# A change to a kernel

A Trainium2 kernel in raw Bass. Each change is traced through the code before it is run; then its result is given, and at the end why.

## The inputs

The reference program's inputs, by name, type and shape:

~~~text
x: float32 [8, 128, 256]
ctx_2048: float32 [8, 128, 256]
L0_xattn_wq: float32 [256, 2048]
L0_xattn_wk: float32 [256, 512]
L0_xattn_wv: float32 [256, 512]
L0_xattn_wo: float32 [2048, 256]
L0_xattn_wk_ctx: float32 [256, 512]
L0_xattn_wv_ctx: float32 [256, 512]
L0_xattn_q_norm_w: float32 [128]
L0_xattn_k_norm_w: float32 [128]
L0_ffn_gate: float32 [8, 256]
L0_ffn_expert_bias: float32 [8]
L0_ffn_w1: float32 [8, 128, 256]
L0_ffn_w2: float32 [8, 256, 128]
L0_ffn_w3: float32 [8, 128, 256]
L0_ffn_shared_w1: float32 [128, 256]
L0_ffn_shared_w2: float32 [256, 128]
L0_ffn_shared_w3: float32 [128, 256]
~~~

## The kernel

This version passes the check below. Parts that the changes do not touch are left out, as marked.

~~~python
from contextlib import ExitStack
import concourse.bass as bass
from concourse import mybir
ALU = mybir.AluOpType
ACT = mybir.ActivationFunctionType
AX_X = mybir.AxisListType.X
F32 = mybir.dt.float32
BF16 = mybir.dt.bfloat16
FP16 = mybir.dt.float16
P = 128
ROPE_THETA = 10000.0
LN_EPS = 1e-5
# ... lines 13 to 28 left out
def ahead_of(b, g, n, last):
    if g + n < 4:
        return b, g + n
    return None if last else (b + 1, g + n - 4)
def xattn_moe_kernel(nc, x, ctx, wq, wk, wv, wo, wk_ctx, wv_ctx, q_norm_w, k_norm_w,
# ... lines 34 to 36 left out
    H = wq.shape[1] // P
    G = wk.shape[1] // P
    R = H // G
    E, HID, _ = w1.shape
    TOP_K = 2
    GW = R * P
# ... lines 43 to 46 left out
    with ExitStack() as stack:
        def sb(name, shape, dt=F32):
            return stack.enter_context(nc.sbuf_tensor(name, shape, dt))
        def sem(name):
            return stack.enter_context(nc.semaphore(name))
        x_all = sb("x_all", [P, B, D])
        xn2_all = sb("xn2_all", [P, B, D])
        wq32 = sb("wq32", [P, DC, H * P])
# ... lines 55 to 58 left out
        wq_hi = sb("wq_hi", [P, DC, H * P], FP16)
        wq_lo = sb("wq_lo", [P, DC, H * P], FP16)
# ... lines 61 to 64 left out
        wo_hi = sb("wo_hi", [P, H, D], FP16)
        wo_lo = sb("wo_lo", [P, H, D], FP16)
# ... lines 67 to 81 left out
        power = sb("power", [P, R])
        eps_q = sb("eps_q", [P, R])
# ... lines 84 to 114 left out
        q_ss = sb("q_ss", [P, G, R])
        q_me = sb("q_me", [P, G, R])
        q_r = sb("q_r", [P, G, R])
# ... lines 118 to 137 left out
        nmax = sb("nmax", [P, R])
        nbias = sb("nbias", [P, R])
        den = sb("den", [P, R])
        rden = sb("rden", [P, R])
        probs = sb("probs", [P, R, 2 * P])
# ... lines 143 to 185 left out
        sc_ps = stack.enter_context(nc.psum_tensor("sc_ps", [P, R, 2 * P], F32))
# ... lines 187 to 241 left out
        kc_norm = sem("kc_norm")
# ... lines 243 to 249 left out
        k_t12 = sem("k_t12")
        k_added = sem("k_added")
        k_norm = sem("k_norm")
        k_turned = sem("k_turned")
        k_high = sem("k_high")
        k_ready = sem("k_ready")
        vc_proj = sem("vc_proj")
        vc_high = sem("vc_high")
        vc_ready = sem("vc_ready")
        v_proj = sem("v_proj")
        v_high = sem("v_high")
        v_ready = sem("v_ready")
        q_proj = sem("q_proj")
        q_sq = sem("q_sq")
        q_mean = sem("q_mean")
        q_root = sem("q_root")
        q_t12 = sem("q_t12")
        q_added = sem("q_added")
        q_turned = sem("q_turned")
        q_high = sem("q_high")
        q_ready = sem("q_ready")
        s_done = sem("s_done")
        s_max = sem("s_max")
        s_bias = sem("s_bias")
        s_exp_half = sem("s_exp_half")
# ... lines 275 to 280 stand in the diff
        pv_done = sem("pv_done")
        o_high = sem("o_high")
        o_ready = sem("o_ready")
        wo_done = sem("wo_done")
        x1_ready = sem("x1_ready")
        l2_stat = sem("l2_stat")
        l2_aggr = sem("l2_aggr")
        l2_var = sem("l2_var")
        l2_rstd = sem("l2_rstd")
        l2_done = sem("l2_done")
        t_sh2 = sem("t_sh2")
        t_sh13 = sem("t_sh13")
        r_sh2 = sem("r_sh2")
        r_sh13 = sem("r_sh13")
        n_turned = [sem(f"n_turned{i}") for i in range(B // 2)]
        n_ready = [sem(f"n_ready{i}") for i in range(B // 2)]
        g_logit = sem("g_logit")
        g_exp = sem("g_exp")
        g_step = sem("g_step")
        sh_up = sem("sh_up")
        sh_silu = sem("sh_silu")
        sh_hid = sem("sh_hid")
        e_scaled = sem("e_scaled")
        e_scaled2 = sem("e_scaled2")
        e_scaled3 = sem("e_scaled3")
        g_weight = sem("g_weight")
        d_xbT = [sem(f"d_xbT{i}") for i in range(NX)]
        e_up = sem("e_up")
        e_silu = sem("e_silu")
        e_hid = sem("e_hid")
        e_down = sem("e_down")
        y_down = sem("y_down")
        y_added = sem("y_added")
        def flat(ap):
            return ap.rearrange("p a b -> p (a b)")
        sc_a, sc_b = flat(sc_ps[:, 0:2, :]), flat(sc_ps[:, 2:4, :])
        up_pairs = ((sc_a, pt_ps[:, 0, :]), (sc_b, pt_ps[:, 1, :]))
        def up_banks(k):
            return up_pairs[k % 2]
# ... lines 320 to 327 stand in the diff
            n, e = k // E, k % E
            return (xb[k % NB][:, :, t, :], xn2_all[:, n * TT + t, :].rearrange("p (c d) -> p c d", c=DC),
                    weight[:, n * TT + t, e:e + 1])
        block = stack.enter_context(nc.Block())
        quarter_heads = H // 4
        own_wo = slice(2 * quarter_heads, H)
        def parts(w):
            return w.rearrange("(c p) n -> p c n", p=P)
        @block.sync
        def _(sp):
            xt = x.rearrange("b l d -> l b d")
            sp.dma_start(x_all[:, 0:1, :], xt[:, 0:1, :]).then_inc(d_x0, 16)
            sp.dma_start(ctx_b[:], ctx[0, :, :]).then_inc(d_ctx, 16)
            sp.dma_start(wkc[:], parts(wk_ctx)).then_inc(d_wkc, 16)
            sp.dma_start(wk32[:], parts(wk)).then_inc(d_wk, 16)
            sp.dma_start(cos_sb[:], cos).then_inc(d_tab, 16)
            sp.dma_start(sin_sb[:], sin_signed).then_inc(d_tab, 16)
            sp.dma_start(qw_sb[:], q_norm_w.partition_broadcast(P)).then_inc(d_tab, 16)
            sp.dma_start(kw_sb[:], k_norm_w.partition_broadcast(P)).then_inc(d_tab, 16)
            sp.dma_start(kw_col[:], k_norm_w.unsqueeze(1)).then_inc(d_kw, 16)
            for g in range(G):
                cols = slice(g * GW, (g + 1) * GW)
                sp.dma_start(wq32[:, :, cols], parts(wq)[:, :, cols]).then_inc(d_wq[g], 16)
                if g == 1:
                    sp.dma_start(wvc[:], parts(wv_ctx)).then_inc(d_wvc, 16)
# ... lines 353 to 411 left out
        def _(act):
            def copy(out_, in_, scale=1.0):
                return nc.scalar.activation(out_, in_, ACT.Copy, scale=scale)
            act.wait_ge(c_zero, 1)
            copy(warm[:], scale_x[:])
            def split_high(src, dst):
                copy(dst, src, W_SCALE).then_inc(w_hi, 1)
            def ln_high(nb):
# ... lines 420 to 424 left out
                copy(x_hi, xs[:]).then_inc(ln_hi, 1)
            def in_copies(nb):
                act.wait_ge(in_turned, nb + 1)
                copy(xT[:].rearrange("p a c t -> p (a c t)"), turn[:, 0:256].bitcast(FP16)).then_inc(xT_ready, 1)
                copy(flat(cT[:]), turn[:, 256:512], CW).then_inc(cT_ready, 1)
            def ctx_high(nb):
                act.wait_ge(d_ctx, 16 * (nb + 1))
                act.wait_ge(vc_proj, nb)
                seen(act, d_cT, 16 * (nb - 1))
                copy(c16[:, 0], ctx_b[:], C_SCALE).then_inc(c_high, 1)
            def wc_split(i):
# ... lines 436 to 439 left out
                copy(dst, src[:], W_SCALE).then_inc(wc_high, 1)
# ... lines 441 to 447 left out
            def kc_squares(nb):
                seen(act, kc_mean, nb)
                squares(turn, kc_ss, kc_junk, kc_proj, nb + 1, float(P) ** -0.5, kc_sq)
# ... lines 451 to 457 left out
            def q_copy(b, g):
                act.wait_ge(q_turned, G * b + g + 1)
                copy(qT_hi[:], turn[:], Q_SCALE / XW).then_inc(q_high, 1)
            def kc_scale(nb):
                act.wait_ge(kc_root, nb + 1)
                seen(act, kc_turned, nb)
                for g in range(G):
                    cols = slice(g * P, (g + 1) * P)
                    last = copy(kc_n[:, cols], turn[:, cols], kc_r[:, g:g + 1])
                last.then_inc(kc_norm, 1)
            def kc_copy(nb):
                act.wait_ge(kc_turned, nb + 1)
                copy(kT_hi[:, :, 0, :], turn[:].rearrange("p (g t) -> p g t", g=G), kw_scaled[:]).then_inc(kc_high, 1)
            def k_copy(nb):
                act.wait_ge(k_turned, nb + 1)
                copy(kT_hi[:, :, 1, :], proj[0][:].rearrange("p (g t) -> p g t", g=G), K_SCALE).then_inc(k_high, 1)
            def vc_copy(b):
                act.wait_ge(vc_proj, b + 1)
                seen(act, pv_done, G * b)
                copy(v_hi[:, 0, :], proj[1][:], V_SCALE / CW).then_inc(vc_high, 1)
            def v_copy(b):
                act.wait_ge(v_proj, b + 1)
                seen(act, pv_done, G * b)
                copy(v_hi[:, 1, :], turn[:], V_SCALE / XW).then_inc(v_high, 1)
            def exps(b, g, between=()):
                u = G * b + g
                act.wait_ge(s_bias, u + 1)
                seen(act, p_turned, u)
                for h in range(R):
                    if h == R // 2:
                        for step in between:
                            step(b + 1)
                    last = nc.scalar.activation(probs[:, h, :], sc_ps[:, h, :], ACT.Exp, bias=nbias[:, h:h + 1],
                                                scale=q_r[:, g, h:h + 1], accum_out=den[:, h:h + 1])
# ... lines 492 to 497 stand in the diff
                    copy(pT_hi[:, a, :], pt_ps[:, a, :], P_SCALE).then_inc(p_high, 1)
            def o_copy(u, g):
                act.wait_ge(pv_done, u + 1)
                copy(oT_hi[:, g, :], o_ps[:], O_SCALE / (P_SCALE * V_SCALE)).then_inc(o_high, 1)
            def wo_split(i):
                act.wait_ge(*((d_wo, 16) if i < 2 else (wo_scaled, 1)))
                heads = slice(i * quarter_heads, (i + 1) * quarter_heads)
                copy(wo_hi[:, heads, :], wo32[:, heads, :], W_SCALE if i < 2 else 1.0).then_inc(wo_high, 1)
            def xn_copy(i):
                act.wait_ge(n_turned[i], 1)
                copy(xn2T[:, :, i * 2 * P:(i + 1) * 2 * P],
                     xn2_banks[i].rearrange("p (c t) -> p c t", c=DC)).then_inc(n_ready[i], 1)
            ln_high(0)
            in_copies(0)
            act.wait_ge(d_wk, 16)
            split_high(wk32[:], wk_hi[:])
            act.wait_ge(d_wq[0], 16)
            split_high(wq32[:, :, 0:GW], wq_hi[:, :, 0:GW])
            wc_split(0)
            kc_squares(0)
            act.wait_ge(d_wq[1], 16)
            split_high(wq32[:, :, GW:2 * GW], wq_hi[:, :, GW:2 * GW])
            act.wait_ge(d_kw, 16)
            copy(kw_scaled[:], kw_col[:], K_SCALE).then_inc(c_kw, 1)
            kc_scale(0)
            k_squares(0)
            act.wait_ge(c_kw, 1)
            kc_copy(0)
            act.wait_ge(d_wq[2], 16)
            split_high(wq32[:, :, 2 * GW:3 * GW], wq_hi[:, :, 2 * GW:3 * GW])
            q_squares(0, 0)
            k_copy(0)
            q_copy(0, 0)
            act.wait_ge(d_wq[3], 16)
            split_high(wq32[:, :, 3 * GW:4 * GW], wq_hi[:, :, 3 * GW:4 * GW])
            q_squares(0, 1)
            act.wait_ge(d_wv, 16)
            split_high(wv32[:], wv_hi[:])
            wc_split(1)
# ... lines 537 to 555 stand in the diff
                        v_copy(b)
# ... lines 557 to 573 stand in the diff
                    if first and g == 2:
                        wo_split(2)
            row(0, True, False)
            with act.Fori(1, B - 1) as b:
                row(b, False, False)
            row(B - 1, False, True)
            def turned(dst, bank, made, signal, blocks="p e c n -> p (e c n)"):
                act.wait_ge(made, 1)
                copy(dst.rearrange(blocks), bank).then_inc(signal, 1)
            def gate_exp(n):
                act.wait_ge(g_logit, n + 1)
                nc.scalar.activation(flat(r_exp[:, n * TT:(n + 1) * TT, :]), gate_ps[n], ACT.Exp,
                                     scale=-1.0).then_inc(g_exp, 1)
            def e_scale(k):
                act.wait_ge(g_weight, k // E + 1)
                if k >= NB:
                    token_turned(act, k - NB)
                dst, src, w = tile_of(k, 0)
                copy(dst, src, w).then_inc(e_scaled3, 1)
            def e_act(k):
                act.wait_ge(e_up, k + 1)
                if k >= 2:
                    act.wait_ge(e_hid, k - 1)
                nc.scalar.activation(silu_e[:, k % 2, :], up_banks(k)[0], ACT.Silu).then_inc(e_silu, 1)
            o_copy(G * B - 2, G - 2)
            gate_exp(0)
# ... lines 600 to 622 left out
        def _(pool):
# ... lines 624 to 665 left out
            def kc_roots(nb):
                seen(pool, kc_norm, nb)
                inv_rms(kc_ss[:], kc_me[:], kc_r[:], eps_kc, kc_sq, kc_mean, kc_root, nb + 1)
# ... lines 669 to 678 left out
            def q_roots(b, g):
                u = G * b + g
                seen(pool, s_exp, u - 3)
                inv_rms(q_ss[:, g, :], q_me[:, g, :], q_r[:, g, :], eps_q, q_sq, q_mean, q_root, u + 1)
# ... lines 683 to 686 left out
                nc.gpsimd.tensor_tensor(q_rot[:], q_t1[:], q_t2[:], ALU.add).then_inc(q_added, 1)
            ln_root(0)
            ln_low(0)
            pool.wait_ge(d_tab, 64)
            HW = P // 2
            for w, c, s in ((kw_sb, k_cos, k_sin), (qw_sb, q_cos, q_sin)):
                nc.gpsimd.tensor_tensor(c[:], cos_sb[:], w[:], ALU.mult)
                nc.gpsimd.tensor_tensor(s[:, 0:HW], sin_sb[:, 0:HW], w[:, HW:P], ALU.mult)
                nc.gpsimd.tensor_tensor(s[:, HW:P], sin_sb[:, HW:P], w[:, 0:HW], ALU.mult).then_inc(c_tab, 1)
            kc_roots(0)
            k_roots(0)
            k_scale(0)
            q_add(0, 0)
            q_roots(0, 0)
            q_add(0, 1)
            q_roots(0, 1)
            nc.gpsimd.memset(lower[:], 1.0).then_inc(c_low0, 1)
            pool.wait_ge(c_low0, 1)
            nc.gpsimd.affine_select(out=lower[:], in_=lower[:], compare_op=ALU.is_gt, fill=0.0, base=0,
                                    pattern=[[1, E], [-1, E]], channel_multiplier=0).then_inc(c_low, 1)
            def row(b, first, last, cast=None):
                for g in range(G):
                    if g == 1 and not last:
                        ln_low(b + 1)
                    if (g in (0, 3) or first) and ahead_of(b, g, 2, last):
# ... lines 712 to 724 stand in the diff
                        l2_root(b - 1)
# ... lines 726 to 732 stand in the diff
                                                scale_w[:].unsqueeze(2).broadcast_to([P, H // 2, D]),
                                                ALU.mult).then_inc(wo_scaled, 1)
                    if first and g == 3:
                        pool.wait_ge(wo_high, 4)
                        nc.gpsimd.tensor_tensor(wo_lo[:, own_wo, :], wo32[:, own_wo, :], wo_hi[:, own_wo, :],
                                                ALU.subtract).then_inc(wo_low2, 1)
                    if cast:
                        for i in cast_slots[g]:
                            cast(i)
            row(0, True, False)
            cast_slots = ((0,), (1,), (), (2, 3))
            quarter = E // 4
            w2_32 = w1_32[:].rearrange("p e (c h) -> p e c h", c=DC)
            def cast_to(dst, src, loaded, signal):
                def quarter_cast(i):
                    if i == 0:
                        pool.wait_ge(loaded, 16)
                    e = slice(i * quarter, (i + 1) * quarter)
                    nc.gpsimd.tensor_copy(dst[:, e], src[:, e]).then_inc(signal, 1)
                return quarter_cast
            row(1, False, False, cast_to(w1_b, w1_32, d_w1, w1_cast))
            row(2, False, False, cast_to(w3_b, w1_32, d_w3, w3_cast))
            row(3, False, False, cast_to(w2_b, w2_32, d_w2, w2_cast))
            with pool.Fori(4, B - 1) as b:
                row(b, False, False)
# ... lines 758 to 775 left out
        def _(dve):
# ... lines 777 to 802 left out
            def ctx_low(nb):
                dve.wait_ge(c_high, nb)
                low(c16[:, 1], ctx_b[:], C_SCALE, c16[:, 0]).then_inc(c_low16, 1)
# ... lines 806 to 817 left out
            def q_low(b, g):
                dve.wait_ge(q_high, G * b + g + 1)
                low(qT_lo[:], turn[:], Q_SCALE / XW, qT_hi[:]).then_inc(q_ready, 1)
            def vc_low(b):
                dve.wait_ge(vc_high, b + 1)
                low(v_lo[:, 0, :], proj[1][:], V_SCALE / CW, v_hi[:, 0, :]).then_inc(vc_ready, 1)
# ... lines 824 to 831 left out
                heads = slice(i * quarter_heads, (i + 1) * quarter_heads)
                low(wo_lo[:, heads, :], wo32[:, heads, :], W_SCALE, wo_hi[:, heads, :]).then_inc(wo_low, 1)
            def k_turn(nb):
                dve.wait_ge(k_proj, nb + 1)
                seen(dve, k_added, nb)
                rotate(proj[1], k_t1, k_t2, k_cos, k_sin, k_t12)
            def k_add(nb):
                dve.wait_ge(k_t12, nb + 1)
                seen(dve, k_norm, nb)
                nc.vector.tensor_tensor(k_sum[:], k_t1[:], k_t2[:], ALU.add).then_inc(k_added, 1)
            def q_turn(b, g):
                u = G * b + g
                dve.wait_ge(q_proj, u + 1)
                seen(dve, q_added, u)
                rotate(proj[g % 2], q_t1, q_t2, q_cos, q_sin, q_t12)
            def scores_max(b, g):
                u = G * b + g
                dve.wait_ge(s_done, u + 1)
                nc.vector.tensor_reduce(nmax[:], sc_ps[:], AX_X, ALU.max, negate=True).then_inc(s_max, 1)
                dve.wait_ge(s_max, u + 1)
                dve.wait_ge(q_root, u + 1)
                seen(dve, s_exp, u)
                nc.vector.tensor_tensor(nbias[:], nmax[:], q_r[:, g, :], ALU.mult).then_inc(s_bias, 1)
            def normalise(b, g):
                u = G * b + g
# ... lines 857 to 863 stand in the diff
                for a in range(2):
                    dve.wait_ge(p_high, 2 * u + 1 + a)
                    low(pT_lo[:, a, :], pt_ps[:, a, :], P_SCALE, pT_hi[:, a, :]).then_inc(p_ready, 1)
            def residual(b):
                dve.wait_ge(wo_done, b + 1)
                nc.vector.scalar_tensor_tensor(out=x_all[:, b, :], in0=proj[0][:, 0:D],
                                               scalar=1.0 / (O_SCALE * W_SCALE), in1=x_all[:, b, :], op0=ALU.mult, op1=ALU.add).then_inc(x1_ready, 1)
                dve.wait_ge(d_x, 16)
                dve.wait_ge(x1_ready, b + 1)
                nc.vector.bn_stats(ln2_st[:], x_all[:, b, :]).then_inc(l2_stat, 1)
                dve.wait_ge(d_x, 16)
                dve.wait_ge(l2_stat, b + 1)
                nc.vector.bn_aggr(ln2_mv[:], ln2_st[:]).then_inc(l2_aggr, 1)
            def second_norm(b):
                dve.wait_ge(l2_rstd, b + 1)
                nc.vector.tensor_scalar(xn2_all[:, b, :], x_all[:, b, :], ln2_mv[:, 0:1], ln2_rs[:, 0:1],
                                        ALU.subtract, ALU.mult).then_inc(l2_done, 1)
            def xn_copy(i):
                dve.wait_ge(n_turned[i], 1)
                nc.vector.tensor_copy(xn2T[:, :, i * 2 * P:(i + 1) * 2 * P],
                                      xn2_banks[i].rearrange("p (c t) -> p c t", c=DC)).then_inc(n_ready[i], 1)
            ln_stats(0)
            dve.wait_ge(ln_stat, 1)
            ln_gather(0)
            ln_scale(0)
            split_low(wk32[:], wk_hi[:], wk_lo[:], 1)
            split_low(wq32[:, :, 0:GW], wq_hi[:, :, 0:GW], wq_lo[:, :, 0:GW], 2)
            wc_split(0)
            dve.wait_ge(c_tab, 2)
            k_turn(0)
            k_add(0)
            split_low(wq32[:, :, GW:2 * GW], wq_hi[:, :, GW:2 * GW], wq_lo[:, :, GW:2 * GW], 3)
            q_turn(0, 0)
            dve.wait_ge(c_kw, 1)
            kc_low(0)
            split_low(wq32[:, :, 2 * GW:3 * GW], wq_hi[:, :, 2 * GW:3 * GW], wq_lo[:, :, 2 * GW:3 * GW], 4)
            k_low(0)
            q_low(0, 0)
            q_turn(0, 1)
            split_low(wq32[:, :, 3 * GW:4 * GW], wq_hi[:, :, 3 * GW:4 * GW], wq_lo[:, :, 3 * GW:4 * GW], 5)
            dve.wait_ge(d_x, 16)
            def row(b, first, last):
                for g in range(G):
                    u = G * b + g
                    if g == 1 and first:
                        ln_scale(b + 1)
                    scores_max(b, g)
                    if g == 3 and first:
# ... lines 912 to 923 stand in the diff
                        q_turn(*ahead_of(b, g, 2, last))
                    if g == 0 and not last:
                        ln_stats(b + 1)
                        dve.wait_ge(ln_stat, b + 2)
                    if g == 2 and last:
                        xn_copy(0)
                    if g == 3 and not last:
                        kc_low(b + 1)
                        k_low(b + 1)
                    normalise(b, g)
                    if g == 3 and first:
                        wo_split(1)
                    if g == 2 and not last:
                        k_turn(b + 1)
                    if g == 0 and not last:
                        ln_gather(b + 1)
                    if g == 1 and not first:
                        residual(b - 1)
                    if g == 1 and first:
# ... lines 943 to 956 stand in the diff
            row(B - 1, False, True)
            steps = [0]
            def then_wait(ins):
                steps[0] += 1
                ins.then_inc(g_step, 1)
                dve.wait_ge(g_step, steps[0])
            def router(n, part):
                ts = slice(n * TT, (n + 1) * TT)
                if part == 0:
                    dve.wait_ge(g_exp, n + 1)
                    then_wait(nc.vector.tensor_scalar(r_den[:, ts], r_exp[:, ts], 1.0, None, ALU.add))
                    then_wait(nc.vector.reciprocal(score[:, ts], r_den[:, ts]))
                    then_wait(nc.vector.tensor_tensor(key[:, ts], score[:, ts],
                                                      bias_sb[:].unsqueeze(1).broadcast_to([P, TT, E]), ALU.add))
                if part == 1:
                    rival = key[:, ts].unsqueeze(2).broadcast_to([P, TT, E, E])
                    own = key[:, ts].unsqueeze(3).broadcast_to([P, TT, E, E])
                    nc.vector.tensor_tensor(tied[:, ts], rival, own, ALU.is_equal)
                    then_wait(nc.vector.tensor_tensor(ahead[:, ts], rival, own, ALU.is_gt))
                if part == 2:
                    then_wait(nc.vector.tensor_tensor(tied[:, ts], tied[:, ts],
                                                      lower[:].unsqueeze(1).broadcast_to([P, TT, E, E]), ALU.mult))
                    then_wait(nc.vector.tensor_tensor(ahead[:, ts], ahead[:, ts], tied[:, ts], ALU.add))
                if part == 3:
                    then_wait(nc.vector.tensor_reduce(rank[:, ts], ahead[:, ts], AX_X, ALU.add))
# ... lines 982 to 999 left out
            p_low(G * B - 1)
# ... lines 1001 to 1034 left out
        def _(pe):
# ... lines 1036 to 1043 left out
            def project_ctx(b, bank, w, hi, lo, signal):
                if isinstance(b, int) and b == 0:
                    terms = ((cT, w),)
                else:
                    terms = ((cT_hi, hi), (cT_hi, lo), (cT_lo, hi))
                for i, (a, w) in enumerate(terms):
                    for c in range(DC):
                        last = nc.tensor.matmul(bank[:], a[:, c, :], w[:, c, :], start=(i == 0 and c == 0),
                                                stop=(i == len(terms) - 1 and c == DC - 1))
                last.then_inc(signal, 1)
            def turn_inputs():
                pe.wait_ge(ln_lo, 1)
                pe.wait_ge(ln_hi, 1)
                pe.wait_ge(d_ctx, 16)
                x16 = turn[:, 0:256].bitcast(FP16)
                for a, src in enumerate((x_hi, x_lo)):
                    for c in range(DC):
                        nc.tensor.transpose(x16[:, (a * DC + c) * P:(a * DC + c + 1) * P],
                                            src[:, c * P:(c + 1) * P], ident16[:])
                for c in range(DC):
                    last = nc.tensor.transpose(turn[:, 256 + c * P:256 + (c + 1) * P], ctx_b[:, c * P:(c + 1) * P],
                                               ident[:])
                last.then_inc(in_turned, 1)
            def kc(nb):
                if isinstance(nb, int) and nb == 0:
# ... lines 1069 to 1075 stand in the diff
                if isinstance(nb, int) and nb == 0:
                    pe.wait_ge(kc_norm, 1)
                else:
                    pe.wait_ge(q_ready, G * nb + 1)
                for g in range(G):
                    last = nc.tensor.transpose(turn[:, g * P:(g + 1) * P], kc_n[:, g * P:(g + 1) * P], ident[:])
                last.then_inc(kc_turned, 1)
            def normed(b):
                if isinstance(b, int) and b == 0:
                    pe.wait_ge(xT_ready, 1)
                else:
                    pe.wait_ge(d_xT, 16 * b)
            def k(nb):
                normed(nb)
                seen(pe, q_sq, G * nb)
                project(proj[1], wk_hi, wk_lo, slice(0, G * P), k_proj)
            def k_turn(nb):
                pe.wait_ge(k_norm, nb + 1)
                pe.wait_ge(q_sq, G * nb + 1)
                for g in range(G):
                    last = nc.tensor.transpose(proj[0][:, g * P:(g + 1) * P], k_rot[:, g * P:(g + 1) * P], ident[:])
                last.then_inc(k_turned, 1)
            def q(b, g):
                if g == 0:
                    normed(b)
                    seen(pe, q_sq, G * b - 1)
                    seen(pe, x1_ready, b - 1)
                if g == 1:
                    pe.wait_ge(k_sq, b + 1)
                if g == 2:
                    pe.wait_ge(k_ready, b + 1)
                if g == 3:
                    pe.wait_ge(vc_ready, b + 1)
                project(proj[g % 2], wq_hi, wq_lo, slice(g * GW, (g + 1) * GW), q_proj)
# ... lines 1110 to 1124 stand in the diff
            def vc(b):
                if isinstance(b, int) and b == 0:
                    pe.wait_ge(d_wvc, 16)
                else:
                    pe.wait_ge(wc_low, 2)
                pe.wait_ge(q_sq, G * b + 2)
                project_ctx(b, proj[1], wvc, wvc_hi, wvc_lo, vc_proj)
            def v(b):
                pe.wait_ge(q_ready, G * b + 2)
                project(turn, wv_hi, wv_lo, slice(0, G * P), v_proj)
            def scores(b, g):
                u = G * b + g
                def product(a, w, h, start):
                    nc.tensor.matmul(sc_ps[:, h, :], a[:, h * P:(h + 1) * P],
                                     w[:, g, :, :].rearrange("p a t -> p (a t)"),
                                     start=start, stop=False, skip_group_check=True)
                pe.wait_ge(q_high, u + 1)
                if g == 0:
                    pe.wait_ge(k_high, b + 1)
                    pe.wait_ge(kc_high, b + 1)
                for pair in range(2):
                    seen(pe, (s_exp_half, s_exp)[pair], u)
                    heads = (2 * pair, 2 * pair + 1)
                    for h in heads:
                        product(qT_hi, kT_hi, h, h == heads[0])
                    if pair == 0:
                        pe.wait_ge(q_ready, u + 1)
                    for h in heads:
                        product(qT_lo, kT_hi, h, False)
                if g == 0:
                    pe.wait_ge(k_ready, b + 1)
                    pe.wait_ge(kc_ready, b + 1)
                for h in range(R):
                    product(qT_hi, kT_lo, h, False)
                    last = nc.tensor.matmul(sc_ps[:, h, P:2 * P], identb[:], causal[:], start=False,
                                            stop=(h % 2 == 1), skip_group_check=True)
                last.then_inc(s_done, 1)
# ... lines 1162 to 1167 stand in the diff
                        last = nc.tensor.transpose(pt_ps[:, a, h * P:(h + 1) * P], probs[:, h, a * P:(a + 1) * P],
                                                   ident[:])
                last.then_inc(p_turned, 1)
            def mix(u, g):
                seen(pe, o_ready, u)
                for a in range(2):
                    pe.wait_ge(p_ready, 2 * u + 1 + a)
                    for i, (v, p) in enumerate(((v_hi, pT_hi), (v_lo, pT_hi), (v_hi, pT_lo))):
                        last = nc.tensor.matmul(o_ps[:], v[:, a, g * P:(g + 1) * P], p[:, a, :],
                                                start=(a == 0 and i == 0), stop=(a == 1 and i == 2))
                last.then_inc(pv_done, 1)
            def out_quarter(g):
                if g == 0:
                    pe.wait_ge(wo_low2, 1)
                    pe.wait_ge(wo_low, 2)
                    pe.wait_ge(r_sh2, 1)
                pe.wait_ge(o_ready, G * (B - 1) + g + 1)
                for h in range(g * R, (g + 1) * R):
                    for i, (o, w) in enumerate(((oT_hi, wo_hi), (oT_hi, wo_lo), (oT_lo, wo_hi))):
                        last = nc.tensor.matmul(proj[0][:, 0:D], o[:, g, (h % R) * P:(h % R + 1) * P], w[:, h, :],
# ... lines 1188 to 1199 stand in the diff
                        last = nc.tensor.matmul(proj[0][:, 0:D], o[:, h // R, (h % R) * P:(h % R + 1) * P],
                                                w[:, h, :], start=(h == 0 and i == 0), stop=(h == H - 1 and i == 2))
                last.then_inc(wo_done, 1)
            def turn_down_gate():
                pe.wait_ge(d_sh, 80)
                pe.wait_ge(x1_ready, B - 1)
                for c in range(DC):
                    nc.tensor.transpose(proj[0][:, c * P:(c + 1) * P], sh2[:, c, :], ident[:])
                for c in range(DC):
                    last = nc.tensor.transpose(proj[0][:, D + c * E:D + (c + 1) * E], gate_sb[:, c * P:(c + 1) * P],
                                               ident[0:E, 0:E])
                last.then_inc(t_sh2, 1)
            def turn_shared():
                for a, src in enumerate((sh1, sh3)):
                    for c in range(DC):
                        last = nc.tensor.transpose(turn[:, (a * DC + c) * P:(a * DC + c + 1) * P],
                                                   src[:, c * P:(c + 1) * P], ident[:])
                last.then_inc(t_sh13, 1)
            def turn_xn2(i, free):
                pe.wait_ge(*free)
                pe.wait_ge(l2_done, 2 * i + 2)
                for c in range(DC):
                    for t in range(2):
                        last = nc.tensor.transpose(xn2_banks[i][:, (2 * c + t) * P:(2 * c + t + 1) * P],
                                                   xn2_all[:, 2 * i + t, c * P:(c + 1) * P], ident[:])
                last.then_inc(n_turned[i], 1)
# ... lines 1226 to 1232 left out
                                                gateT[:, c, :], start=(c == 0), stop=(c == DC - 1))
                last.then_inc(g_logit, 1)
            def keep_warm(count):
                for _ in range(count):
                    nc.tensor.matmul(o_ps[:, 0:P], identb[:], causal[:], start=True, stop=True)
            pe.wait_ge(c_ready, 1)
            keep_warm(32)
            turn_inputs()
            keep_warm(16)
            pe.wait_ge(d_wkc, 16)
            kc(0)
            pe.wait_ge(w_lo, 1)
            k(0)
            pe.wait_ge(w_lo, 2)
            q(0, 0)
            keep_warm(24)
            kc_turn(0)
            pe.wait_ge(w_lo, 3)
            q(0, 1)
            keep_warm(16)
            k_turn(0)
            keep_warm(8)
            q_turn(0, 0)
            keep_warm(20)
            def row(b, first, last):
# ... lines 1258 to 1267 stand in the diff
                        q(*ahead_of(b, g, 2, last))
                    if g == 3 and not last:
# ... lines 1270 to 1276 stand in the diff
                        if not first:
                            mix(u - 1, G - 1)
                        else:
                            pe.wait_ge(w_lo, G + 2)
# ... lines 1281 to 1287 stand in the diff
                        turn_down_gate()
                        turn_xn2(0, (q_sq, G * B))
                        turn_xn2(1, (q_ready, G * B))
                    if g == 3 and last:
                        pe.wait_ge(r_sh2, 1)
                        logits(0)
                        turn_shared()
                    if g:
                        mix(u - 1, g - 1)
            row(0, True, False)
            with pe.Fori(1, B - 1) as b:
                row(b, False, False)
            row(B - 1, False, True)
            U = G * B
            turn_xn2(2, (s_exp, U))
            out_quarter(0)
            turn_probs(B, 0)
            out_quarter(1)
            mix(U - 1, G - 1)
            out_quarter(2)
            out_quarter(3)
            def expert_up(k):
                token_turned(pe, k)
                if k >= 2:
                    pe.wait_ge(e_hid, k - 1)
# ... lines 1313 to 1400 left out
~~~

## The check

Each version is built for the chip and then run in the instruction-level simulator with its race detector on. The run must end, and the outputs must be finite and agree with the reference within bounds. A version can fail by a data race, a semaphore race, a deadlock, NaN or inf, wrong values, a read of memory that it has not written, or a refusal by the build. The simulator fills memory that was never written with NaN and refuses most reads of bytes that still belong to an earlier tile.

## Change 1, to the kernel above

~~~diff
--- before.py
+++ after.py
@@ -275,6 +275,7 @@
         s_exp = sem("s_exp")
         s_rden = sem("s_rden")
         s_probs = sem("s_probs")
+        s_probs_act = sem("s_probs_act")
         p_turned = sem("p_turned")
         p_high = sem("p_high")
         p_ready = sem("p_ready")
@@ -320,8 +321,11 @@
         shared_banks = (o_ps[:], turn[:])
         gate_ps = (proj[1][:, 0:TT * E], turn[:, 0:TT * E])
         xn2_banks = (proj[1][:], turn[:], sc_a, sc_b)
+        by_act = (1, 2, 0, 0)
         half_e = (slice(0, E // 2), slice(E // 2, E))
         wT_landed = 16 * 3 * len(half_e)
+        def act_normalised(b, g):
+            return 2 * b + g
         def token_turned(eng, k):
             eng.wait_ge(d_xbT[k % NX], 16 * (k // NX + 1))
         def tile_of(k, t):
@@ -492,6 +496,12 @@
                     if h == R // 2 - 1:
                         last.then_inc(s_exp_half, 1)
                 last.then_inc(s_exp, 1)
+            def normalise_rest(b, g):
+                u = G * b + g
+                act.wait_ge(s_rden, u + 1)
+                for h in range(R - by_act[g], R):
+                    last = copy(probs[:, h, :], probs[:, h, :], rden[:, h:h + 1])
+                last.then_inc(s_probs_act, 1)
             def p_copy(u):
                 act.wait_ge(p_turned, u + 1)
                 for a in range(2):
@@ -537,19 +547,29 @@
             def row(b, first, last):
                 for g in range(G):
                     u = G * b + g
-                    if ahead_of(b, g, 1, last):
+                    if g in (0, 3) and ahead_of(b, g, 1, last):
                         q_copy(*ahead_of(b, g, 1, last))
                     if g == 1 and first:
                         ln_high(b + 1)
+                    if g == 2 and not last:
+                        kc_scale(b + 1)
                     if g or not first:
                         p_copy(u - 1)
+                    if g in (1, 2):
+                        q_copy(b, g + 1)
                     exps(b, g, (kc_copy, k_copy) if g == 3 and not last else ())
                     if g == 1 and not first and not last:
                         ln_high(b + 1)
-                    if g == 2 and not last:
-                        kc_squares(b + 1)
+                    if g == 0:
+                        vc_copy(b)
+                    if g == 0 and not last:
+                        ctx_high(b + 1)
                     if ahead_of(b, g, 2, last):
                         q_squares(*ahead_of(b, g, 2, last))
+                    if g == 1 and not last:
+                        kc_squares(b + 1)
+                    if by_act[g]:
+                        normalise_rest(b, g)
                     if first and g == 3:
                         wo_split(3)
                     if g == 0:
@@ -557,17 +577,12 @@
                     if (g or not first) and not (g == 3 and last):
                         o_copy(u - 1, (g - 1) % G)
                     if g == 2 and not last:
-                        kc_scale(b + 1)
                         k_squares(b + 1)
                     if g == 2 and last:
                         act.wait_ge(t_sh2, 1)
                         copy(gateT[:].rearrange("p c e -> p (c e)"), proj[0][:, D:D + DC * E])
                         copy(sh2T[:], proj[0][:, 0:D]).then_inc(r_sh2, 1)
                         xn_copy(1)
-                    if g == 0:
-                        vc_copy(b)
-                    if g == 0 and not last:
-                        ctx_high(b + 1)
                     if first and g == 1:
                         wo_split(0)
                         wo_split(1)
@@ -712,13 +727,12 @@
                         q_add(*ahead_of(b, g, 2, last))
                     if g == 0 and first:
                         ln_root(b + 1)
-                    if g == 2 and not last:
-                        kc_roots(b + 1)
                     if ahead_of(b, g, 2, last):
                         if g in (1, 2) and not first:
                             q_add(*ahead_of(b, g, 2, last))
-                        if g != 2:
-                            q_roots(*ahead_of(b, g, 2, last))
+                        if g == 1 and not last:
+                            kc_roots(b + 1)
+                        q_roots(*ahead_of(b, g, 2, last))
                     if g == 0 and not first and not last:
                         ln_root(b + 1)
                     if g == 1 and not first:
@@ -726,7 +740,6 @@
                     if g == 2 and not last:
                         k_roots(b + 1)
                         k_scale(b + 1)
-                        q_roots(b + 1, 0)
                     if first and g == 1:
                         pool.wait_ge(d_wo, 16)
                         nc.gpsimd.tensor_tensor(wo32[:, own_wo, :], wo32[:, own_wo, :],
@@ -857,7 +870,7 @@
                 dve.wait_ge(s_exp, u + 1)
                 nc.vector.reciprocal(rden[:], den[:]).then_inc(s_rden, 1)
                 dve.wait_ge(s_rden, u + 1)
-                for h in range(R):
+                for h in range(R - by_act[g]):
                     last = nc.vector.tensor_scalar(probs[:, h, :], probs[:, h, :], rden[:, h:h + 1], None, ALU.mult)
                 last.then_inc(s_probs, 1)
             def p_low(u):
@@ -912,12 +925,14 @@
                         wo_split(0)
                     if first and g == 0:
                         split_low(wv32[:], wv_hi[:], wv_lo[:], G + 2)
-                    if ahead_of(b, g, 1, last):
+                    if g in (0, 3) and ahead_of(b, g, 1, last):
                         q_low(*ahead_of(b, g, 1, last))
+                    if g or not first:
+                        p_low(u - 1)
+                    if g in (1, 2):
+                        q_low(b, g + 1)
                     if g == 1 and not first and not last:
                         ln_scale(b + 1)
-                    if g or not first:
-                        p_low(u - 1)
                     if g == 2 and not first:
                         second_norm(b - 1)
                     if ahead_of(b, g, 2, last):
@@ -943,14 +958,13 @@
                         wc_split(1)
                     if g == 0:
                         v_low(b)
+                        vc_low(b)
+                    if g == 0 and not last:
+                        ctx_low(b + 1)
                     if g or not first:
                         o_low(u - 1, (g - 1) % G)
                     if g == 2 and not last:
                         k_add(b + 1)
-                    if g == 0:
-                        vc_low(b)
-                    if g == 0 and not last:
-                        ctx_low(b + 1)
             row(0, True, False)
             with dve.Fori(1, B - 1) as b:
                 row(b, False, False)
@@ -1069,7 +1083,7 @@
                     pe.wait_ge(cT_ready, 1)
                 else:
                     pe.wait_ge(d_cT, 16 * nb)
-                    pe.wait_ge(q_ready, G * nb)
+                    pe.wait_ge(q_ready, G * nb - 1)
                     pe.wait_ge(wc_low, 1)
                 project_ctx(nb, turn, wkc, wkc_hi, wkc_lo, kc_proj)
             def kc_turn(nb):
@@ -1110,15 +1124,18 @@
             def q_turn(b, g, last=False):
                 pe.wait_ge(q_added, G * b + g + 1)
                 if g == 0:
-                    pe.wait_ge(kc_norm, b + 1)
                     if isinstance(b, int) and b == 0:
                         pe.wait_ge(kc_ready, 1)
+                    else:
+                        pe.wait_ge(q_ready, G * b)
                 if g == 1:
                     pe.wait_ge(kc_ready, b + 1)
                 if g == 2:
                     pe.wait_ge(v_ready, b + 1)
                 if g == 3:
                     pe.wait_ge(q_ready, G * b + g)
+                    if not last:
+                        pe.wait_ge(kc_norm, b + 2)
                 for h in range(R):
                     last_ = nc.tensor.transpose(turn[:, h * P:(h + 1) * P], q_rot[:, h * P:(h + 1) * P], ident[:])
                 last_.then_inc(q_turned, 1)
@@ -1162,6 +1179,8 @@
             def turn_probs(b, g):
                 u = G * b + g - 1
                 pe.wait_ge(s_probs, u + 1)
+                if by_act[(g - 1) % G]:
+                    pe.wait_ge(s_probs_act, act_normalised(b, g))
                 seen(pe, p_ready, 2 * u)
                 for a in range(2):
                     for h in range(R):
@@ -1188,12 +1207,14 @@
                                                 start=(h == 0 and i == 0), stop=(h == H - 1 and i == 2))
                 if g == G - 1:
                     last.then_inc(wo_done, 1)
-            def out_proj(b):
+            def out_proj(b, last):
                 pe.wait_ge(o_ready, G * b + G - 1)
                 pe.wait_ge(q_sq, G * b + G + 3)
                 pe.wait_ge(wo_low2, 1)
                 pe.wait_ge(wo_low, 2)
                 for h in range(H):
+                    if h == H // 2 and not last:
+                        kc(b + 2)
                     if h == H - R:
                         pe.wait_ge(o_ready, G * b + G)
                     for i, (o, w) in enumerate(((oT_hi, wo_hi), (oT_hi, wo_lo), (oT_lo, wo_hi))):
@@ -1258,10 +1279,12 @@
                 for g in range(G):
                     u = G * b + g
                     scores(b, g)
-                    if ahead_of(b, g, 1, last):
+                    if g in (0, 3) and ahead_of(b, g, 1, last):
                         q_turn(*ahead_of(b, g, 1, last), last)
                     if g or not first:
                         turn_probs(b, g)
+                    if g in (1, 2):
+                        q_turn(b, g + 1, last)
                     if first and g < 2:
                         pe.wait_ge(w_lo, g + 4)
                     if ahead_of(b, g, 2, last):
@@ -1270,7 +1293,6 @@
                         kc_turn(b + 1)
                         k_turn(b + 1)
                     if g == 2 and not last:
-                        kc(b + 1)
                         k(b + 1)
                     if g == 0:
                         vc(b)
@@ -1281,7 +1303,9 @@
                         v(b)
                     if g == 1:
                         if not first:
-                            out_proj(b - 1)
+                            out_proj(b - 1, last)
+                        else:
+                            kc(1)
                         pe.wait_ge(vc_ready, b + 1)
                         pe.wait_ge(v_ready, b + 1)
                     if g == 2 and last:
~~~

### Trace

1. The hunks in order.
   - New semaphore `s_probs_act`.
   - `by_act = (1, 2, 0, 0)` and `act_normalised(b, g) = 2 * b + g`.
   - `normalise_rest` on ACT scales the last heads of `probs` by `rden`.
   - ACT row: `q_copy(b, g+1)` goes behind `p_copy` for g = 1, 2. `kc_scale` goes before `p_copy` at g = 2, and `kc_squares` moves to g = 1. `vc_copy` and `ctx_high` go before `q_squares`.
   - Pool row: `kc_roots` moves to g = 1, and `q_roots(b+1, 0)` goes before `k_roots`.
   - DVE: `normalise` covers fewer heads, `q_low` and `p_low` swap at g = 1, 2, and `vc_low` and `ctx_low` go before `o_low`.
   - PE `kc` waits `G * nb - 1`.
   - PE `q_turn` has new waits for g = 0 and g = 3.
   - PE `turn_probs` gains a wait.
   - PE `out_proj` calls `kc(b + 2)` at `H // 2`. Row 0 calls `kc(1)`. The `kc` at g = 2 is removed.

2. Counts of `s_probs_act`. `normalise_rest` runs for g = 0 and g = 1 only, one increment each. After (b,0) the value is 2b+1, after (b,1) it is 2b+2. `turn_probs(b,1)` tests `by_act[0]` and waits 2b+1. `turn_probs(b,2)` tests `by_act[1]` and waits 2b+2. g = 3 tests `by_act[2]` = 0 and g = 0 tests `by_act[3]` = 0, as does the tail call `turn_probs(B, 0)`. For b = 0, 1 and B-1 the values are 1, 2, then 3, 4, then 2B-1, 2B. They agree.

3. Heads. `sc_ps[:, 2:4]` and the score pairs give R = 4. At g = 0 DVE does heads 0..2 and ACT head 3. At g = 1 DVE does 0, 1 and ACT 2, 3. No head is missed or done twice. `copy` with a `[P, 1]` scale in SBUF is legal on ACT, and the Trainium skill's ScalarE page allows a per-partition pointer scale.

4. Is the ACT read of `probs` ordered after the exps that wrote it? `s_exp` goes to DVE, `reciprocal(...)` increments `s_rden`, and ACT waits `s_rden, u + 1`. That also covers `rden`. Can the next `reciprocal` overwrite `rden` under ACT? It waits `s_exp` u+2. Those exps wait `p_turned` u+1, and that transpose waited `s_probs_act`. The chain is closed by semaphores. The same `p_turned` wait guards the next write of `probs`.

5. The bank `turn` over a middle row b.
   - g = 0: PE `q_turn(b,1)`, then `v(b)` behind `q_ready` 4b+2.
   - g = 1: `q_turn(b,2)` behind `v_ready` b+1, then `kc(b+1)` inside `out_proj(b-1)`. Its wait is `G * nb - 1` = 4b+3. `q_low(b,2)` is the (4b+3)th increment, so both readers are done.
   - g = 2: `q_turn(b,3)` waits `kc_norm, b + 2`. `kc_norm` follows `kc_squares` and `kc_scale` on ACT, so both reads of `turn` are over.
   - g = 3: `q_turn(b+1,0)` waits `q_ready` 4(b+1), which is `q_low(b,3)`. Then `kc_turn(b+1)` waits `q_ready` 4b+5.

6. Does `kc_turn(b+1)` still see `kc_n` complete, since the `kc_norm` wait left `q_turn` for g = 0? PE passed `kc_norm` b+2 at `q_turn(b,3)`, one step earlier. For b = 0 `kc_turn(0)` waits `kc_norm, 1` itself, and `q_turn(0,0)` waits `kc_ready, 1`. In the last row `last` is true, so neither `kc` nor the wait exists. Row B-2 passes `last` False and issues `kc(B-1)`.

7. `kc` amid the output accumulation. `out_proj` accumulates in `proj[0]`, `kc` in `turn`. By the Trainium skill's PSUM page a `first_mm` clears only its own bank, so the open group keeps its bits. In the loop `out_proj(b - 1, last)` gives `kc(b + 1)`, and row 0 gives `kc(1)`. Each row gets exactly one.

8. Inputs of the earlier `kc(b+1)`. It waits `d_cT` 16(b+1). `ctx_high(b+1)` on ACT and `ctx_low(b+1)` on DVE are both in g = 0. `ctx_high` waits `vc_proj` b+1, from `vc(b)` in PE g = 0, so `cT_hi` and `cT_lo` have lost their last reader. The SP lines that issue the transposes are left out. Even if SP served `xT` first, that input needs `exps(b,1)`, `ln_scale` and `ln_low`, none of which waits on `kc(b+1)`. `wc_low` 1 has its source in the DVE preamble.

9. Deadlock at g = 0. ACT: `q_copy(b,1)`, `p_copy`, `exps`, `vc_copy`, `ctx_high`, `q_squares(b,2)`, `normalise_rest`, `v_copy`, `o_copy`. `vc_copy` needs `vc(b)` and `pv_done` 4b, from `mix(4b-1)`. PE reaches both after `turn_probs(b,0)` and `q(b,2)`. `mix` needs `p_low(4b-1)`, which DVE does before its `normalise`, and `o_ready` 4b-1 from the previous row. DVE then does `normalise(b,0)`, `v_low`, `vc_low`, `ctx_low`, `o_low`. ACT supplies `s_exp`, `vc_high`, `c_high`, `v_high`, `o_high` without needing the later ones of DVE. No cycle.

10. Deadlock at g = 1. PE: `scores(b,1)`, `turn_probs(b,1)`, `q_turn(b,2)`, `q(b,3)`, `out_proj(b-1)`. The last waits `o_ready` 4b-1, `q_sq` 4b+3 and later `o_ready` 4b, all from g = 0 work. ACT: `p_copy(4b)`, `q_copy(b,2)`, `exps(b,1)`, `q_squares(b,3)`, `kc_squares(b+1)`, `normalise_rest(b,1)`. `kc_squares` waits for PE's `kc`, and PE's `kc` needs only `q_low(b,2)` and `d_cT`. DVE does `p_low`, then `q_low`, matching ACT and PE order. Pool's `kc_roots` then `q_roots(b,3)` wait `kc_sq` and `q_sq`, both coming from ACT. No cycle.

11. g = 2. ACT's `kc_scale(b+1)` waits `kc_root` b+2, given by Pool in g = 1. Pool's `q_roots(b+1,0)` waits `q_sq` 4b+5, and ACT does that before `k_squares`. `q_copy(b,3)` needs `q_turn(b,3)`, which needs `kc_norm`, issued earlier on ACT. `turn_probs(b,2)` needs `s_probs_act` 2b+2 from the end of g = 1. At g = 3 all three engines keep `q` before `p`. Nothing turns back.

12. Other banks. `vc(b)` writes `proj[1]`, and `q(b,3)` waits `vc_ready` b+1, now reached earlier. `out_proj(b-1)` takes `proj[0]` after `q_sq` 4b+3 and after PE's own `q_added` wait in `q_turn(b,2)`. `q(b+1,0)` waits `x1_ready` b. The full waits of `squares` and `rotate` are left out, but the change does not alter them. If squares wait on the rotation, DVE's `q_turn` still precedes `normalise`, so step 9 stands.

13. Row 0. `q_turn(0,1)` meets `kc_ready` 1. `kc(1)` waits `q_ready` 3, from `q_low(0,2)` in g = 1. `q_turn(0,3)` waits `kc_norm` 2, given by `kc_scale(1)`. Pool's `kc_roots(1)` sits before the `d_wo` wait. `q_roots(1,0)` is now reached through `ahead_of(0,2,2)`. Each root appears once.

14. Weighing. Every moved access to `turn`, `proj`, `probs` and `rden` has a wait with the right count, and the engine orders have no cycle. The riskiest access is `kc(b+1)` in `turn` between `q_turn(b,2)` and `q_turn(b,3)`. It is closed by `pe.wait_ge(q_ready, G * nb - 1)` and `pe.wait_ge(kc_norm, b + 2)`. What remains is the unseen SP order. The forecast is that the version passes.

Verdict before the run: it passes the check (chance of passing: 87 in 100).

### Result

The version deadlocked.

~~~text
DeadlockException: Deadlock detected!
simulate(): machine quiescent with 20 timeline(s) still parked — deadlock:
  core 0 I-1536: parked on SemWait { wait: SyncWait { sync_type: semaphore, id: 197, ant_name: Some("o_high"), wait_mode: sem_ge_reg, wait_value: None, wait_reg: Some("DVE_tmp_1429") }, receive_overhead_ns: 7 }
  core 0 I-2537: parked on SemWait { wait: SyncWait { sync_type: semaphore, id: 192, ant_name: Some("s_probs_act"), wait_mode: sem_ge_reg, wait_value: None, wait_reg: Some("PE_tmp_2533") }, receive_overhead_ns: 12 }
  core 0 I-507: parked on SemWait { wait: SyncWait { sync_type: semaphore, id: 152, ant_name: Some("kc_proj"), wait_mode: sem_ge_reg, wait_value: None, wait_reg: Some("Activation_tmp_458") }, receive_overhead_ns: 8 }
[cut]
~~~

## Trying a fix

The message is cut; it shows DVE on `o_high`, PE on `s_probs_act` and ACT on `kc_proj`, all with register values. In `out_proj(b, last)` the first pass of `for h in range(H)` rebinds `last` to a matmul instruction. At `h == H // 2` that object is true, so `not last` is false and `kc(b + 2)` is never issued. Row 0 has its own `kc(1)`. In row 1, ACT's `kc_squares(b + 1)` waits for `kc_proj` 3 while only 2 arrive. ACT therefore reaches neither `normalise_rest(b, 1)`, for which PE waits in `turn_probs(b, 2)` at 2b + 2, nor `o_copy(4b)`, for which DVE's `o_low` waits. The added parameter and test set this off. The repair must keep the flag apart from the instruction; renaming the flag does so. `q_turn` already uses `last_` for its instruction.

~~~diff
--- before.py
+++ after.py
@@ -1208,5 +1208,5 @@
                 if g == G - 1:
                     last.then_inc(wo_done, 1)
-            def out_proj(b, last):
+            def out_proj(b, final):
                 pe.wait_ge(o_ready, G * b + G - 1)
                 pe.wait_ge(q_sq, G * b + G + 3)
@@ -1214,5 +1214,5 @@
                 pe.wait_ge(wo_low, 2)
                 for h in range(H):
-                    if h == H // 2 and not last:
+                    if h == H // 2 and not final:
                         kc(b + 2)
                     if h == H - R:
~~~

With `final` untouched by the loop, each middle row issues `kc(b + 1)` once, and the last row issues none, so `kc_proj` reaches b + 2 before `kc_squares` needs it. New in the run is `kc` amid the open group in `proj[0]`; it writes `turn`, another bank, behind `q_ready` 4b + 3. The main risk is the left-out SP order behind `d_cT`, or a later fault that the early stop hid. Both seem less likely than a pass. Chance of passing: 84 in 100.

The patched version passed the check.

The run confirms that a `kc` issued in each middle row ends the deadlock, and that no fault behind it shows in the simulator; the patched version was not run on a chip. Renaming the flag cures the fault: the only waits it adds are those inside the `kc` calls that the change meant to issue, and it gives up no part of the change. The run did not test each hunk of change 1 alone. The printed lines show no other place that needs the same mend.

## Why change 1 failed

The deciding rule is Python name binding in the builder, read from the code: a parameter and a later assignment in the same function are one name, and the test at `h == H // 2` runs only after h = 0 has already assigned it. This holds for every call, whatever flag was passed.

The renamed flag makes the builder emit the missing instructions, so the program itself changes. A chip would hang too, because the failing program holds no further instruction that could raise the semaphore. The kernel before the change issued `kc(b + 1)` from `row`, whose own `last` its printed lines never rebind.

The trace in hindsight. Step 7 went wrong: "In the loop `out_proj(b - 1, last)` gives `kc(b + 1)`... Each row gets exactly one." The argument was followed by value, and the body was not run for h = 0 up to H // 2. The changed `q_turn` beside it uses `last_` for its instruction and takes `last` as its flag, a printed hint.

Step 6 repeats the error with "issues `kc(B-1)`". Step 5 places `kc(b+1)` in `turn` at g = 1, and step 10 rests its deadlock check on "PE's `kc` needs only `q_low(b,2)` and `d_cT`": in rows 1 and later of the failing version no such call exists. Step 1 already lists the call as made, and step 8 checks the inputs of a `kc(b+1)` that exists only in row 0. Step 11 inherits this for `kc_scale` and `kc_norm`, and step 14 rests on all of them. Step 10 has two smaller slips that do not bear on the failure: the count `o_ready` 4b-1 comes from `o_low` at g = 3 of the previous row, not from g = 0, and `kc` also waits for `wc_low` 1. The semaphore arithmetic for `s_probs_act` in step 2 is right, but it presumes that ACT gets past `kc_squares`. The patched version emits the call that these steps assumed, and it passed.

To carry over. When a change adds a flag parameter to a builder function, check whether anything that runs before a test of the flag assigns that name. In a loop this includes lines printed below the test, which an earlier pass has already run. Count the producer calls actually emitted per row against the waits on their semaphore.
